# A change to a kernel

A Trainium2 kernel in raw Bass. Each change is traced through the code before it is run; then its result is given, and at the end why.

## The inputs

From the reference program:

~~~python
kernel_name = 'mk_audio_tower_d1_tok_aud1d512_r4_b42581'
~~~

The reference program's inputs, by name, type and shape:

~~~text
x: float32 [32, 120000]
L0_attn_nu: float32 [128]
L0_attn_theta: float32 [128]
L0_attn_gamma_real: float32 [128]
L0_attn_gamma_imag: float32 [128]
L0_ffn_Wr: float32 [128, 8]
L0_ffn_W1: float32 [8, 128, 512]
L0_ffn_b1: float32 [8, 512]
L0_ffn_W2: float32 [8, 512, 128]
L0_ffn_b2: float32 [8, 128]
~~~

## The kernel

This version passes the check below. Parts that the changes do not touch are left out, as marked.

~~~python
from contextlib import ExitStack
import numpy as np
import concourse.bass as bass
from concourse import mybir
ALU = mybir.AluOpType
ACT = mybir.ActivationFunctionType
AX = mybir.AxisListType
F32 = mybir.dt.float32
F16 = mybir.dt.float16
I32 = mybir.dt.int32
U16 = mybir.dt.uint16
P = 128
D = 128
# ... lines 14 to 17 left out
L = 120
LAST = FRAMES - (CHUNKS - 1) * L
HB = ROWS // 2
COLS = HB * CHUNKS
PADDED = L * CHUNKS
EPS = 1e-5
E, F, CAP = 8, 512, 1024
FC = F // P
GROUPS = ((0, 32), (32, 64), (64, 128))
# ... lines 27 to 30 left out
TALLY = 120
# ... lines 32 to 35 left out
SLOT_TILES = CAP // P
PAIRS = E // 2
# ... lines 38 to 44 left out
TURN = RING * SLOTS
# ... lines 46 to 48 left out
PIECE = 5
# ... lines 50 to 54 left out
END_BANKS = (6, 7, 0, 1)
BUSY_AT_START, BUSY_AT_ENDS, BUSY_AT_PRODUCTS = 8, 10, 14
TWO_PI = 2 * np.pi
C1 = 6.28125
C2 = float(np.float32(int((TWO_PI - C1) * 2**21) / 2**21))
C3 = float(np.float32(TWO_PI - C1 - C2))
MAGIC = 1.5 * 2.0**23
PI_IN = 3.1415925
def constants():
    k, t = np.arange(D)[:, None].astype(np.float64), np.arange(D)[None, :].astype(np.float64)
    scale = np.full((D, 1), np.sqrt(2.0 / D))
    scale[0, 0] = np.sqrt(1.0 / D)
    basis = (scale * np.cos(np.pi * (2.0 * t + 1.0) * k / (2.0 * D))).astype(np.float32)
    p = np.arange(P)
    times = np.concatenate([np.arange(L + 1), np.arange(L - 1, -1, -1)])
    group = (p[:, None] % E == p[None, :] % E).astype(np.float32)
    block = np.arange(2 * P).reshape(2, P).T
    base = (block // CHUNKS) * FRAMES + (block % CHUNKS) * L
    unit = np.append(4.0 ** np.arange(ROUNDS - 1, -1, -1), 0.0)
    trials = (unit[:, None] * np.array([1, 2, 3, 0]) - np.array([0, 0, 0.5, 0])).reshape(-1)
    units = np.repeat(unit, 3)
    parts = {
        "identity": np.eye(P),
        "times": np.tile(times, (P, 1)),
        "basis_t": basis.T,
        "ones": np.ones((P, P)),
# ... lines 81 to 87 stand in the diff
        "units": np.tile(units, (P, 1)),
    }
    table, at = [], {}
    n = 0
    for name, a in parts.items():
        a = np.ascontiguousarray(a, np.float32) if a.dtype != np.float32 else a
# ... lines 94 to 96 left out
    return np.concatenate(table, axis=1), at
def half_constants():
    p = np.arange(P)
    same = (p[:, None] == p[None, :]).astype(np.float16)
    in_front = (p[:, None] == p[None, :] - 1).astype(np.float16)
    last_to_first = ((p[:, None] == P - 1) & (p[None, :] == 0)).astype(np.float16)
    parts = {
        "slots": np.tile(np.arange(CAP), (P, 1)),
        "group": p[:, None] % E == p[None, :] % E,
        "before": p[:, None] < p[None, :],
# ... lines 107 to 112 stand in the diff
        at[name] = (n, n + a.shape[1])
        n += a.shape[1]
    return np.concatenate([a.astype(np.float16) for a in parts.values()], axis=1), at
class Steps:
    def __init__(self, eng):
        self.eng, self.n, self.base = eng, 0, 0
    def one(self):
        self.n += 1
        return 1
    def all(self):
        return self.base + self.n
    def loop(self, start, end, per, peel=False):
        at = self.n
        first = start
        if peel:
            yield start
            assert self.n == at + per, (self.n - at, per)
            first = start + 1
        with self.eng.Fori(first, end) as i:
# ... lines 132 to 141 left out
def columns(i, step, first, count):
    if isinstance(i, int):
        return slice(i * step + first, i * step + first + count)
    return bass.ds(i * step + first, count)
def due(value):
    return not isinstance(value, int) or value > 0
def build(nc, x, nu, theta, gamma_r, gamma_i, Wr, W1, b1, W2, b2, out):
# ... lines 149 to 152 left out
    zeros_dram = nc.inline_tensor(np.zeros((HB, D - TAIL), np.float32), name="zeros").ap()
# ... lines 154 to 160 left out
    with ExitStack() as ctx:
        def sb(name, shape, dt=F32):
            return ctx.enter_context(nc.sbuf_tensor(name, shape, dt))
        const = sb("const", [P, NC1])
        cut = {n: const[:, a:b] for n, (a, b) in at.items()}
        wr_c = sb("wr_c", [P, E])
# ... lines 167 to 179 left out
        xin_all = sb("xin", [P, 2, HB, D])
        xin = xin_all[0:L].rearrange("p s (a f) d -> p s a (f d)", f=2)
# ... lines 182 to 202 left out
        b2_all = sb("b2_all", [P, E, D])
        wr_all = sb("wr_all", [P, D, E])
        wr_squares = wr_all[:, 0:HB, :]
        b1_rows = sb("b1_rows", [E * FC, P])
        par_rows = b1_rows[0:4, :]
        b1_cols = sb("b1_cols", [P, E * FC])
        free = {"hid": [hid_all[:, :, :].rearrange("p a b -> p (a b)"), 0],
                "xn": [xn_all[:, :, :].rearrange("p a b -> p (a b)"), 0],
                "xin": [xin_all[:, :, :, :].rearrange("p a b c -> p (a b c)"), 0],
                "setup": [setup[:, :, :].rearrange("p a b -> p (a b)"), 0]}
        def take(where, words):
            region, n = free[where]
            free[where][1] = n + words
            assert n + words <= region.shape[1], where
            return region[:, n:n + words]
        TB = 2 * E
        found = take("hid", E * SLOT_TILES * D).rearrange("p (a b) -> p a b", b=D)
        adds = take("hid", E * SLOT_TILES * D).rearrange("p (a b) -> p a b", b=D)
        take("xn", SEG)
        seen = take("xn", SEG)
        take("xn", 2 * FC * 512 - 2 * SEG)
        acts = xn_all[:, :, :].rearrange("p a b -> p (a b)")[:, 0:2 * FC * 512].rearrange(
            "p (s f n) -> p s f n", s=2, f=FC)
        gone = take("xn", TB * L).rearrange("p (a b) -> p a b", b=L)
        normed_at = free["xn"][1]
        work = [take("xn", TB * L) for _ in range(4)]
        upper, lower = (work[0].bitcast(U16)[:, n * SEG:(n + 1) * SEG] for n in range(2))
        marks = [seen.bitcast(U16)[:, n * SEG:(n + 1) * SEG] for n in range(2)]
        tallied = [seen.bitcast(F16)[:, n * SEG:(n + 1) * SEG] for n in range(2)]
        marks_act = work[1].bitcast(U16)[:, 0:SEG]
        marked_off, numbered = (
            room.bitcast(F16)[:, 0:2 * TB * L].rearrange("p (g k c l) -> p g k c l", g=PAIRS, k=2, l=L)
            for room in (work[0], work[2]))
        keep = take("xin", 4 * L).bitcast(F16).rearrange("p (a b) -> p a b", b=L)
        rank = take("xn", TB * (L + 2) // 2).bitcast(F16).rearrange("p (a b) -> p a b", b=L + 2)
        half_const = take("setup", half_table.shape[1] // 2).bitcast(F16)
        half = {n: half_const[:, a:b] for n, (a, b) in half_at.items()}
        onehot = ring_all[:, :, :, :].rearrange("p a b c -> p (a b c)")[:, 0:2 * CAP].bitcast(F16).rearrange(
            "p (s a b) -> p s a b", s=2, a=2)
        steps = take("xin", TB * (L + 2) // 2).bitcast(F16).rearrange("p (a b) -> p a b", b=L + 2)
        sc = sb("sc", [P, 16])
        delta, wanted_below = sc[:, 3:4], sc[:, 9:10]
        wanted = sb("wanted", [P, PAIRS, 2])
        shared = sb("shared", [P, PAIRS, 4])
        trial = sb("trial", [P, 2, 4])
        prefix = trial[:, 0, 3:4]
        passed = sb("passed", [P, 3])
        spread = sb("spread", [P, 2, E])
        spread_in = sb("spread_in", [P, 3, E])
        bounds = sb("bounds", [P, 2, TB])
        peaks = take("xin", P)
        peaks_of_expert = take("xin", P)
        scores, parts, weight = (take("setup", E * SLOT_TILES).rearrange("p (e m) -> p e m", m=SLOT_TILES)
                                 for _ in range(3))
# ... lines 257 to 265 stand in the diff
        banks = ctx.enter_context(nc.psum_tensor("banks", [P, 8, 512], F32))
        def offsets_bank(pair):
# ... lines 268 to 273 stand in the diff
            return ctx.enter_context(nc.semaphore(name))
        const_in = sem("const_in")
        early_in = sem("early_in")
        banks_zeroed = sem("banks_zeroed")
# ... lines 278 to 298 left out
        dve_own = sem("dve_own")
# ... lines 300 to 355 left out
        spread_in_ready = sem("spread_in_ready")
        spread_done = sem("spread_done")
        totals_ready = sem("totals_ready")
        offsets_ready = sem("offsets_ready")
# ... lines 360 to 365 stand in the diff
        shifted_ready = sem("shifted_ready")
        keep_ready = sem("keep_ready")
        steps_ready = sem("steps_ready")
        rstd3_ready = sem("rstd3_ready")
# ... lines 370 to 385 left out
        rows_out = [sem(f"rows_out{part}") for part in range(2)]
# ... lines 387 to 391 left out
        def out_rows(h, c, rows):
            return bass.AP(out.tensor, c * (L * D) + h * HB * FRAMES * D, [[D, rows], [FRAMES * D, HB], [1, D]])
        R_, ANG, RED, SIN, COS, Q = (setup[:, n, 0:NT] for n in range(6))
        KPAD = setup[:, 0, 0:L - 1 + P]
        def fill(queue, h, i, slot, whole=False):
# ... lines 397 to 401 left out
            for first in range(0, L, SHIFTS):
                zeros = 0 if whole else first
                queue.dma_start(lags[first:first + SHIFTS, slot, :, zeros:L, :].rearrange("p g t w -> p g (t w)"), bass.AP(
                    toeplitz.tensor,
                    i * (TURN * REACH) + (slot * RING * REACH + (L - SHIFTS - first + zeros) * WOVEN),
                    [[WEAVES * REACH * WOVEN, SHIFTS], [REACH * WOVEN, RING // WOVEN], [1, (L - zeros) * WOVEN]])
                    ).then_inc(ring_in[slot], 16)
        def move_ends(queue, h, g, parts=(0, 1)):
            first, end = GROUPS[g]
            queue.wait_ge(e_copied, 8 * h + end // 16)
            for ri in parts:
                queue.dma_start(e2[first:end, ri, HB:COLS],
                                ends[ri:97 + ri:32, first // 16:end // 16, :, 0:COLS - HB]).then_inc(e_moved[g], 16)
        block = ctx.enter_context(nc.Block())
        @block.sync
        def _(sp):
            sp.dma_start(const[:, 0:EYE], const_dram[:, 0:EYE]).then_inc(const_in, 16)
            step = ring_all[:, 0, 0, :].ap[0][0]
            def shifted_kernels(piece):
                first = piece * PIECE
# ... lines 422 to 430 left out
            def weights(e, slot):
                sp.dma_start(w1_ring[:, slot], bass.AP(W1.tensor, e * (D * F) + slot * D * F,
                                                       [[F, D], [1, F]])).then_inc(weights_in[slot], 16)
                sp.dma_start(w2_ring[:, slot], bass.AP(W2.tensor, e * (D * F) + slot * D * F,
                                                       [[D, P], [P * D, FC], [1, D]])).then_inc(weights_in[slot], 16)
# ... lines 436 to 439 left out
            for h in range(2):
# ... lines 441 to 469 left out
                sp.dma_start(xin[last_pair, 1, :, 0:D + TAIL], tail).then_inc(x_in[1], 16)
# ... lines 471 to 476 left out
                def move_states(g):
                    first, end = GROUPS[g]
                    sp.wait_ge(s_ready, 2 * (3 * h + g + 1))
                    for ri in range(2):
                        sp.dma_start(xn[L + ri:L + ri + 1, first:end, :], s2[first:end, ri, :]).then_inc(s_moved[g], 16)
# ... lines 482 to 506 left out
                def store_rows(c):
                    rows = LAST if c == CHUNKS - 1 else L
                    sp.dma_start(out_rows(h, c, rows), hid[0:rows, HB * c:HB * (c + 1), :]).then_inc(rows_out[c // 4], 16)
# ... lines 510 to 521 left out
            for part in range(2):
                sp.wait_ge(rows_out[part], 64 * 2)
# ... lines 524 to 531 left out
        def _(act):
# ... lines 533 to 539 left out
            act.activation(R_, cut["times"], ACT.Exp, scale=par[:, 5:6]).then_inc(decay_ready, 1)
# ... lines 541 to 553 left out
            for h in range(2):
# ... lines 555 to 631 left out
                def raw_logits(c):
                    it = c + CHUNKS * h
                    act.wait_ge(l_part, 4 * it + 4)
                    rows = LAST if c == CHUNKS - 1 else L
                    act.activation(far[:, c * L + h * PADDED:c * L + rows + h * PADDED],
                                   banks[:, logit_bank(c), 0:rows], ACT.Copy).then_inc(raw_copied, 1)
                def keys(n, first, end):
                    valid = FRAMES if end == CHUNKS else end * L
                    part = far[:, PADDED + first * L:PADDED + valid]
                    act.wait_ge(far_copied, CHUNKS + end)
                    act.activation(part, part, ACT.Identity, bias=bound[:, 2:3], scale=-1.0).then_inc(far_ready, 1)
# ... lines 643 to 689 left out
            for n, name in enumerate(("base_high", "base_low")):
                act.activation(rank[:, :, L + n:L + n + 1].rearrange("p (e h) a -> p h (e a)", h=2),
                               cut[name].unsqueeze(2).broadcast_to([P, 2, E]), ACT.Copy).then_inc(base_ready, 1)
            act.wait_ge(b1_turned, 1)
            act.activation(b1_cols[:, :], banks[:, 2, 0:E * FC], ACT.Copy).then_inc(b1_ready, 1)
# ... lines 695 to 708 left out
            def gelus(n):
# ... lines 710 to 712 left out
                for f in range(FC):
                    if g == 0 and f == FC - 1:
                        turned(n + 1)
                    act.wait_ge(up_ready, FC * n + f + 1)
                    act.activation(acts[:, g, f], banks[:, 1 + f, :], ACT.Gelu,
                                   bias=b1_cols[:, FC * e + f:FC * e + f + 1]).then_inc(gelu_ready, 1)
            def weights_of(first, end):
                act.wait_ge(score_ready, end)
                act.activation(parts[:, first:end, :], scores[:, first:end, :], ACT.Exp).then_inc(weight_ready, end - first)
# ... lines 722 to 748 left out
        def _(pe):
# ... lines 750 to 756 left out
            pe.transpose(banks[:, 2, 0:4], par_rows, cut["identity"][0:4, 0:4]).then_inc(params_turned, 1)
            def turn_scales(h, c):
# ... lines 759 to 761 left out
                pe.transpose(banks[:, logit_bank(c), P:P + L],
                             wide[:, c % 2, :, :].rearrange("p b e -> p (b e)"),
                             cut["identity"][0:L, 0:L]).then_inc(scales_turned, 1)
            for h in range(2):
                def turn(n, G, cc, x1):
# ... lines 767 to 773 left out
                    for i in range(4):
                        a, f = i // 2, i % 2
                        mm = pe.transpose(spread_rows[:, a, f], xin[:, n // 4, 2 * (n % 4) + a, f * D:(f + 1) * D],
                                          cut["identity"][0:L, 0:L].rearrange("p (q j) -> p q j", q=2))
                    mm.then_inc(xt_ready, 1)
                def dct(n, G):
# ... lines 780 to 787 left out
                    for i in range(4):
                        mm = pe.matmul(banks[0:L, 2 + n % 4, i * D:(i + 1) * D], xt[:, n % 2, i, :],
                                       cut["basis_t"], start=True, stop=True)
                    mm.then_inc(h_ready, 1)
# ... lines 792 to 808 left out
                if h == 0:
# ... lines 810 to 812 left out
                    pe.matmul(banks[:, 6, 0:E], cut["ones"], wr_c[:, :], start=True, stop=True).then_inc(wr_sum, 1)
# ... lines 814 to 820 left out
                if h == 0:
# ... lines 822 to 824 left out
                    for n, src in enumerate((ANG, RED)):
                        pe.transpose(banks[0:L, 6 + n, 0:D], src[:, L + 1:NT],
                                     cut["identity"]).then_inc(turned_tables, 1)
# ... lines 828 to 835 left out
                for r in range(8):
                    if r >= 4 or due(8 * h):
                        pe.wait_ge(e_copied, 8 * h + max(r - 3, 0))
                    first, end = next(group for group in GROUPS if 16 * r < group[1])
                    for i in range(4):
                        for j in range(4):
                            k = first + (end - first) // 4 * j + 4 * (r - first // 16) + i
                            mm = pe.matmul(banks[32 * j:32 * j + 2, END_BANKS[r % 4], i * COLS:(i + 1) * COLS - HB],
                                           state_w[:, k, :], xn[0:L, k, 0:COLS - HB], start=True, stop=True)
                    mm.then_inc(e_ready, 1)
                def products(i):
                    for n in range(8):
# ... lines 848 to 852 left out
                        for q in range(4):
                            mm = pe.matmul(banks[0:L, 2 + n % 4, q * COLS:(q + 1) * COLS],
# ... lines 855 to 857 left out
                        mm.then_inc(y_ready, 1)
# ... lines 859 to 863 left out
                for i in range(D // TURN):
                    pe.wait_ge(s_moved[min(i, 2)], 32 * (h + 1))
                    products(i)
                    if h == 0 and i == 0:
                        pe.wait_ge(squares_ready, 1)
                        pe.wait_ge(e_copied, 8)
                        pe.matmul(banks[:, 7, 0:1], wr_squares[:, :, :].rearrange("p b e -> p (b e)"),
                                  cut["ones"][:, 0:1], start=True, stop=True).then_inc(bound_sum, 1)
                def turn2(n, c):
# ... lines 873 to 875 left out
                    for j in range(4):
                        mm = pe.transpose(banks[:, n % 2, j * L:(j + 1) * L], hid[:, c * HB + 4 * j + n, :],
                                          cut["identity"][0:L, 0:L])
                    mm.then_inc(t2_ready, 1)
                def logits(n, c):
# ... lines 881 to 884 left out
                    for j in range(4):
                        mm = pe.matmul(banks[32 * j:32 * (j + 1), logit_bank(c), 0:L],
                                       wr_place[:, n, :, :].rearrange("p a b -> p (a b)"), xt[:, n % 2, j, :],
                                       start=n == 0, stop=n == 3)
                    mm.then_inc(l_part, 1)
# ... lines 890 to 892 left out
                for c in range(CHUNKS):
                    for n in range(4):
                        if n < 3:
                            turn2(n + 1, c)
                        elif c + 1 < CHUNKS:
# ... lines 898 to 907 left out
            pe.transpose(banks[:, 2, 0:E * FC], b1_rows[:, :],
                         cut["identity"][0:E * FC, 0:E * FC]).then_inc(b1_turned, 1)
            for phase in range(2):
                for i in turns(pe, 0, ROUNDS if phase else FIRST_ROUNDS):
                    for t in range(2):
                        pe.wait_ge(mark_ready, 2 * i + (2 * FIRST_ROUNDS * phase + t + 1))
                        for n in range(TURNS_OF_TALLY):
                            for j in range(4):
                                first = (4 * n + j) * TALLY
                                mm = pe.matmul(banks[32 * j:32 * (j + 1), 4, t * TALLY:(t + 1) * TALLY],
                                               half["group"][:, 0:32], tallied[t][:, first:first + TALLY],
                                               start=n == 0, stop=n == TURNS_OF_TALLY - 1)
                    mm.then_inc(tally_ready, 1)
                    pe.wait_ge(count_ready, i + (FIRST_ROUNDS * phase + 1))
                    pe.wait_ge(count_act, i + (FIRST_ROUNDS * phase + 1))
                    pe.matmul(banks[:, 4, 2 * TALLY:2 * TALLY + 3], cut["group"], counts[:, 0:3],
                              start=True, stop=True).then_inc(count_spread, 1)
            pe.wait_ge(spread_in_ready, 1)
            pe.matmul(banks[:, 5, 0:E], cut["ones"], spread_in[:, 0, :], start=True, stop=True).then_inc(spread_done, 1)
            def offsets(pair):
# ... lines 928 to 930 left out
                pe.matmul(into[:, 0:8], half["before"],
                          numbered[:, pair, :, :, L - 1:L].rearrange("p k c a -> p (k c a)"), start=True, stop=False)
                pe.matmul(into[:, 1:8:2], half["ones"], last[:, 0], start=False, stop=True)
                pe.matmul(into[:, 8:10], half["ones"], last[:, 0, 0], start=True, stop=False)
                pe.matmul(into[:, 8:10], half["ones"], last[:, 1, 0], start=False, stop=True).then_inc(offsets_ready, 1)
            def differences(pair):
# ... lines 937 to 941 left out
                pe.matmul(into, half["steps"], ranked.rearrange("p a b -> p (a b)"), start=True, stop=False)
                pe.matmul(into.rearrange("p (e h t) -> p h e t", h=2, t=L + 2)[:, 1], half["wrap"],
                          ranked.rearrange("p (e h) t -> p h e t", h=2)[:, 0], start=False, stop=True
                          ).then_inc(shifted_ready, 1)
            def ranks(e, q):
                if q == 0:
                    pe.wait_ge(onehot_ready, e + 1)
# ... lines 949 to 960 stand in the diff
                    pe.wait_ge(ft_copied, n)
                for m in range(4):
                    mm = pe.transpose(banks[:, 0, m * P:(m + 1) * P], normed[:, n // 2 % 2, 4 * (n % 2) + m, :],
                                      cut["identity"])
                mm.then_inc(ft_ready, 1)
            def up(n):
# ... lines 967 to 969 left out
                pe.wait_ge(ft_copied, n + 1)
                for f in range(FC):
                    if g == 0 and f == FC - 1:
                        ffn_turn(n + 1)
                    if n:
                        pe.wait_ge(gelu_ready, FC * (n - 1) + f + 1)
                    pe.matmul(banks[:, 1 + f, :], w1_ring[:, e % 2, f * P:(f + 1) * P], xt_all[:, g],
# ... lines 977 to 984 stand in the diff
                for m in range(4):
                    for f in range(FC):
                        mm = pe.matmul(banks[:, 5 + g, m * D:(m + 1) * D], acts[:, g, f, m * P:(m + 1) * P],
                                       w2_ring[:, e % 2, f, :], start=f == 0, stop=f == FC - 1)
                mm.then_inc(down_ready, 1)
            for pair in range(PAIRS):
                if pair == 2:
                    pe.wait_ge(peak_ready, 1)
                    pe.matmul(banks[:, 4, 0:P], cut["group"], peaks, start=True, stop=True).then_inc(peak_spread, 1)
                if pair == 3:
                    pe.wait_ge(sum_ready, 1)
                    pe.matmul(banks[:, 4, P:P + 1], cut["group"], sc[:, 4:5], start=True, stop=True).then_inc(sum_spread, 1)
                    pe.wait_ge(spread_in_ready, 2)
                    pe.matmul(banks[:, 4, 2 * P:2 * P + 2 * E], cut["ones"],
                              spread_in[:, 1:3, :].rearrange("p a b -> p (a b)"),
                              start=True, stop=True).then_inc(spread_done, 1)
# ... lines 1001 to 1017 stand in the diff
                down(2 * e + 1)
        @block.vector
        def _(dve):
            own = Steps(dve)
# ... lines 1022 to 1031 left out
            dve.tensor_scalar(ANG, cut["times"], par[:, 1:2], None, ALU.mult).then_inc(dve_own, own.one())
            for n, (dst, quarter) in enumerate(((RED, 0.0), (ANG, 0.25))):
                dve.wait_ge(dve_own, own.all())
                dve.tensor_scalar(Q, ANG, float(1 / TWO_PI), quarter, ALU.mult, ALU.add).then_inc(dve_own, own.one())
# ... lines 1036 to 1038 left out
                for part in (C1, C2, C3):
                    dve.wait_ge(dve_own, own.all())
                    dve.scalar_tensor_tensor(dst, Q, -part, src, ALU.mult, ALU.add).then_inc(dve_own, own.one())
                    src = dst
                if n:
                    dve.wait_ge(dve_own, own.all())
                    dve.tensor_scalar(dst, dst, float(np.pi / 2), None, ALU.add).then_inc(dve_own, own.one())
# ... lines 1046 to 1053 left out
            def moments(slots, ready, with_mean):
                dve.wait_ge(dve_own, own.all())
                mean0, sq0, mean1, sq1 = (stats[:, slots, :, n] for n in (1, 2, 4, 5))
                diff, total, var, mean_sum = (small[:, slots, n, :] for n in range(4))
                dve.tensor_tensor(diff, mean0, mean1, ALU.subtract).then_inc(dve_own, own.one())
# ... lines 1059 to 1065 left out
                dve.tensor_tensor(var, diff, total, ALU.add).then_inc(ready, slots.stop - slots.start)
            def scaled(h, c):
# ... lines 1068 to 1070 left out
                rows = LAST if c == CHUNKS - 1 else L
                part = far[:, c * L + h * PADDED:c * L + rows + h * PADDED]
                dve.tensor_tensor(part, part, banks[:, logit_bank(c), P:P + rows], ALU.mult).then_inc(far_copied, 1)
# ... lines 1074 to 1091 left out
            def kernel_tables():
# ... lines 1093 to 1106 left out
                dve.scalar_tensor_tensor(SIN[:, 0:N1], ANG[:, 0:N1], par[:, 2:3], Q[:, 0:N1],
                                         ALU.mult, ALU.subtract).then_inc(kernel_ready, 1)
# ... lines 1109 to 1130 left out
            for h in range(2):
# ... lines 1132 to 1196 left out
                def states(g, levels=range(3)):
                    part = slice(*GROUPS[g])
# ... lines 1199 to 1215 left out
                def add_products(i, late_states=()):
                    for n in range(8):
# ... lines 1218 to 1220 left out
                        rows = hid[:, :, bass.ds(i * TURN + 4 * n, 4)]
                        dve.tensor_tensor(rows, rows, banks[0:L, 2 + n % 4, :].rearrange("p (k n) -> p n k", k=4),
# ... lines 1223 to 1243 left out
                def rows_moments(first, end):
                    if due(end - 2 + CHUNKS * h):
                        dve.wait_ge(rstd2_ready, end - 2 + CHUNKS * h)
                    moments(slice(first % 2, first % 2 + end - first), var2_ready, False)
# ... lines 1248 to 1263 left out
                if h:
                    dve.memset(sc[:, 6:7], TIMES * SEG / 2.0).then_inc(dve_own, own.one())
                    dve.memset(wanted_below, TIMES * (CAP - 0.5)).then_inc(dve_own, own.one())
# ... lines 1267 to 1271 left out
                    dve.tensor_copy(sc[:, 8:9], sc[:, 14:15].bitcast(U16)[:, 1:2]).then_inc(dve_own, own.one())
                    dve.wait_ge(dve_own, own.all())
                    dve.tensor_scalar(trial[:, 1, :], cut["trials"][:, 4 * SKIPPED:4 * SKIPPED + 4], sc[:, 8:9], None,
                                      ALU.add).then_inc(trials_ready, 1)
            scaled(1, CHUNKS - 1)
            def nearest_of_partitions():
                dve.tensor_reduce(sc[:, 0:1], far, AX.X, ALU.min).then_inc(dve_own, own.one())
                dve.wait_ge(dve_own, own.all())
                dve.tensor_scalar(peaks, cut["identity"], sc[:, 0:1], -1.0, ALU.mult, ALU.mult).then_inc(peak_ready, 1)
            def nearest_of_experts():
                dve.wait_ge(peak_spread, 1)
                dve.tensor_tensor(peaks_of_expert, banks[:, 4, 0:P], cut["other_group"], ALU.add).then_inc(dve_own, own.one())
                dve.wait_ge(dve_own, own.all())
                dve.tensor_reduce(sc[:, 1:2], peaks_of_expert, AX.X, ALU.max).then_inc(dve_own, own.one())
# ... lines 1286 to 1288 left out
            def softmax_scales():
                dve.wait_ge(sum_spread, 1)
                dve.reciprocal(sc[:, 5:6], banks[:, 4, P:P + 1]).then_inc(dve_own, own.one())
                dve.tensor_scalar(spread_in[:, 1, :], cut["first_of_expert"], sc[:, 11:12], None, ALU.mult
                                  ).then_inc(dve_own, own.one())
                dve.wait_ge(dve_own, own.all())
                dve.tensor_scalar(spread_in[:, 2, :], cut["first_of_expert"], sc[:, 5:6], None, ALU.mult
# ... lines 1296 to 1298 left out
            for phase, source in enumerate((upper, lower)):
                def count_round(i, k):
# ... lines 1301 to 1306 left out
                    dve.tensor_reduce(counts[:, 0:2], banks[:, 4, 0:2 * TALLY].rearrange("p (t n) -> p t n", t=2),
                                      AX.X, ALU.add).then_inc(count_ready, 1)
                    dve.wait_ge(count_spread, turn - phase)
                    dve.scalar_tensor_tensor(passed[:, :], banks[:, 4, 2 * TALLY:2 * TALLY + 3], wanted_below,
                                             cut["units"][:, columns(i, 6, 3 * k, 3)], ALU.is_lt, ALU.mult,
                                             accum_out=delta).then_inc(dve_own, own.one())
                    dve.wait_ge(dve_own, own.all())
                    dve.tensor_scalar(trial[:, 1 - k, :], cut["trials"][:, columns(i, 8, 4 * (k + 1), 4)],
# ... lines 1315 to 1322 left out
                if phase == 0:
# ... lines 1324 to 1328 left out
                    dve.tensor_copy(trial[:, 0, :], cut["trials"][:, 0:4]).then_inc(dve_own, own.one())
# ... lines 1330 to 1334 left out
            dve.tensor_scalar(spread_in[:, 0, :], cut["first_of_expert"], sc[:, 15:16], None, ALU.mult
                              ).then_inc(spread_in_ready, 1)
            def mark(e):
                if e > 1:
                    dve.wait_ge(row_ready, 2 * e - 2)
                for part in range(2):
                    ins = dve.tensor_scalar(onehot[:, e % 2, part, :], half["slots"],
                                            bounds[:, 1, 2 * e + part:2 * e + part + 1], None, ALU.is_ge)
                ins.then_inc(onehot_ready, 1)
            def extract(pair):
                cols = slice(4 * pair, 4 * pair + 4)
                both = lambda a: a.rearrange("p (e h) l -> p e (h l)", h=2)
                flat = lambda a: a.rearrange("p k c l -> p (k c l)")
                cutoff = banks[:, 5, 2 * pair:2 * pair + 2].unsqueeze(2).broadcast_to([P, 2, 2 * L])
# ... lines 1349 to 1354 stand in the diff
                dve.wait_ge(offsets_ready, pair + 1)
                by_expert = lambda a: a.rearrange("p (e h) -> p e h", h=2)
                below_in_front, equal_in_front, below_in_all = (
                    banks[:, offsets_bank(pair), 16 * pair + a:16 * pair + b] for a, b in ((0, 4), (4, 8), (8, 10)))
                left = wanted[:, pair, :].unsqueeze(2).broadcast_to([P, 2, 2])
                dve.tensor_scalar(wanted[:, pair, :], below_in_all, -1.0, float(CAP), ALU.mult, ALU.add
# ... lines 1361 to 1365 left out
                dve.tensor_tensor(by_expert(bounds[:, 0, cols]), left, by_expert(shared[:, pair, :]), ALU.subtract
# ... lines 1367 to 1376 left out
                    dve.tensor_copy(spread[:, :, :].rearrange("p a b -> p (a b)"),
                                    banks[:, 4, 2 * P:2 * P + 2 * E]).then_inc(dve_own, own.one())
                dve.wait_ge(dve_own, own.all())
                dve.tensor_tensor(rank[:, cols, 0:L], numbered[:, pair, 0], numbered[:, pair, 1], ALU.add
# ... lines 1381 to 1402 stand in the diff
                for m in range(SLOT_TILES):
                    ins = dve.bn_stats(fstats[:, m, :], found[:, e * SLOT_TILES + m, :])
                ins.then_inc(dve_own, own.one())
# ... lines 1406 to 1410 left out
                dve.tensor_tensor(diff, mean0, mean1, ALU.subtract).then_inc(dve_own, own.one())
# ... lines 1412 to 1421 left out
                dve.tensor_scalar(rstd.bitcast(I32), diff.bitcast(I32), -0.5, float(0x5f3759df), ALU.mult, ALU.add
# ... lines 1423 to 1433 left out
            def score_of_found(e):
# ... lines 1435 to 1437 left out
                for m in range(SLOT_TILES):
                    ins = dve.scalar_tensor_tensor(adds[:, e * SLOT_TILES + m, :], found[:, e * SLOT_TILES + m, :],
                                                   mean[:, m:m + 1], wr_all[:, :, e], ALU.subtract, ALU.mult,
# ... lines 1441 to 1445 left out
                dve.tensor_tensor(score, score, spread[:, 0, e:e + 1].broadcast_to([P, SLOT_TILES]),
                                  ALU.subtract).then_inc(score_ready, 1)
            def answer(e, g):
                dve.wait_ge(down_ready, 2 * e + g + 1)
                dve.tensor_tensor(adds[:, e * SLOT_TILES + 4 * g:e * SLOT_TILES + 4 * g + 4, :],
                                  banks[:, 5 + g, :].rearrange("p (m d) -> p m d", m=4),
                                  b2_all[:, e:e + 1, :].broadcast_to([P, 4, D]), ALU.add).then_inc(down_copied, 1)
                if g == 0:
                    dve.wait_ge(weight_ready, e + 1)
                    dve.tensor_tensor(weight[:, e, :], parts[:, e, :],
                                      spread[:, 1, e:e + 1].broadcast_to([P, SLOT_TILES]), ALU.mult).then_inc(dve_own, own.one())
                    dve.wait_ge(dve_own, own.all())
                dve.wait_ge(down_copied, 2 * e + g + 1)
                dst = adds[:, e * SLOT_TILES + 4 * g:e * SLOT_TILES + 4 * g + 4, :]
                if e:
                    dve.tensor_tensor(dst, dst, weight[:, e, 4 * g:4 * g + 4].unsqueeze(2).broadcast_to([P, 4, D]),
# ... lines 1462 to 1472 left out
            for pair in range(PAIRS - 1):
                if pair == 2:
                    nearest_of_partitions()
# ... lines 1476 to 1487 stand in the diff
                if e == 1:
                    score_of_found(1)
# ... lines 1490 to 1497 stand in the diff
                    score_of_found(4)
# ... lines 1499 to 1507 stand in the diff
            pool.memset(powers[:, :], -0.5).then_inc(powers_ready, 1)
            for h in range(2):
                pool.memset(far[:, FRAMES + h * PADDED:PADDED + h * PADDED], FAR).then_inc(pads_ready, 1)
            pool.wait_ge(powers_ready, 1)
            for h in range(2):
# ... lines 1513 to 1515 left out
                def tiles(cc, slot, factors_done, factors_due, shifts_done, shifts_due):
                    it = 2 * cc + (slot + CHUNKS * h)
                    last_tiles = bass.ds(cc * (2 * HB) + (HB * slot + ACT_END), HB - ACT_END)
                    scale, shift = (small[:, slot, n, ACT_END:HB].unsqueeze(2).broadcast_to([L, HB - ACT_END, D])
# ... lines 1520 to 1536 left out
                if h == 0:
                    pool.wait_ge(mu_ready, 3)
                    for level in range(2):
# ... lines 1540 to 1544 left out
                        pool.tensor_tensor(mu_parts[:, 2:4], mu[:, level, 1:3], real.broadcast_to([P, 2]),
                                           ALU.mult).then_inc(powers_of_mu, 1)
                        pool.wait_ge(powers_of_mu, 5 * level + 2)
                        pool.tensor_tensor(mu[:, level + 1, 0:1], mu_parts[:, 0:1], mu_parts[:, 1:2],
                                           ALU.subtract).then_inc(powers_of_mu, 1)
# ... lines 1550 to 1578 left out
            rows = out.rearrange("b f d -> (b f) d")
            def find(n):
                e, m = n // SLOT_TILES, n % SLOT_TILES
                if m % 4 == 0:
                    pool.wait_ge(index_ready, 2 * e + m // 4 + 1)
# ... lines 1584 to 1628 left out
~~~

## The check

Each version is built for the chip and then run in the instruction-level simulator with its race detector on. The run must end, and the outputs must be finite and agree with the reference within bounds. A version can fail by a data race, a semaphore race, a deadlock, NaN or inf, wrong values, a read of memory that it has not written, or a refusal by the build. The simulator fills memory that was never written with NaN and refuses most reads of bytes that still belong to an earlier tile.

## Change 1, to the kernel above

~~~diff
--- before.py
+++ after.py
@@ -81,7 +81,9 @@
         "group": group,
         "other_group": (group - 1) * 3e38,
         "first_of_expert": (p[:, None] == np.arange(E)[None, :]),
-        "slot_numbers": p[:, None] + P * np.arange(SLOT_TILES)[None, :],
+        "slots_back": L + (P + 1) * (p[:, None] + P * np.arange(SLOT_TILES)[None, :]),
+        "least": np.where(p < L, -1.0, -2.0 * CAP)[:, None],
+        "most": np.where(p < L, 0.0, 2.0 * CAP)[:, None],
         "base_high": base // P,
         "base_low": base % P,
         "trials": np.tile(trials, (P, 1)),
@@ -107,6 +109,7 @@
         "ones": np.ones((P, P)),
         "steps": same - in_front,
         "wrap": -last_to_first,
+        "weigh": np.where(p < L, 1.0, np.where(p == L, -P, -1.0))[:, None] * np.array([1.0, 0.0]),
     }
     at, n = {}, 0
     for name, a in parts.items():
@@ -257,9 +260,7 @@
         counts = sb("counts", [P, 4])
         normed = xn_all[:, :, :].rearrange("p a b -> p (a b)")[
             :, normed_at:normed_at + 2 * SLOT_TILES * D].rearrange("p (s m d) -> p s m d", s=2, m=SLOT_TILES)
-        marked = take("xin", 4 * L).rearrange("p (a b) -> p a b", b=L)
-        place = sb("place", [P, 3, 4])
-        base2 = sb("base2", [P, 4, 2])
+        marked = take("xin", 4 * P).bitcast(F16).rearrange("p (q n) -> p q n", q=2)[0:L + 2]
         index = sb("index", [P, E * SLOT_TILES], I32)
         fstats = take("xn", SLOT_TILES * 6).rearrange("p (m n) -> p m n", m=SLOT_TILES)
         fsmall = take("xn", 3 * 7 * SLOT_TILES).rearrange("p (s n m) -> p s n m", s=3, n=7)
@@ -268,6 +269,9 @@
             return 0 if pair < PAIRS - 1 else 5
         def rank_bank(e, q):
             return 6 if q and e < E - 1 else 7
+        def places(e, q):
+            first = 64 + 8 * e + 4 * q if e < E - 1 else 0
+            return banks[:, 5 if e < E - 1 else 7, first:first + 4]
         def logit_bank(c):
             return 4 + c % 4
         def sem(name):
@@ -360,6 +364,8 @@
         onehot_ready = sem("onehot_ready")
         row_ready = sem("row_ready")
         row_used = sem("row_used")
+        marked_ready = sem("marked_ready")
+        place_ready = sem("place_ready")
         index_ready = sem("index_ready")
         rank_ready = sem("rank_ready")
         base_ready = sem("base_ready")
@@ -949,12 +955,19 @@
                     pe.wait_ge(steps_ready, e // 2 + 1)
                 if e:
                     pe.wait_ge(row_used, 2 * e + q - (0 if q and e == E - 1 else 1))
+                if q and e == E - 1:
+                    pe.wait_ge(index_ready, 2 * e + q)
+                for part in range(2):
+                    mm = pe.matmul(banks[0:L + 2, rank_bank(e, q), :], steps[:, 2 * e + part, :],
+                                   onehot[:, e % 2, part, 4 * q * P:4 * (q + 1) * P],
+                                   start=part == 0, stop=part == 1)
+                mm.then_inc(row_ready, 1)
+            def place(e, q):
+                pe.wait_ge(marked_ready, 2 * e + q + 1)
                 for m in range(4):
-                    for part in range(2):
-                        mm = pe.matmul(banks[:, rank_bank(e, q), m * (L + 2):(m + 1) * (L + 2)],
-                                       onehot[:, e % 2, part, (4 * q + m) * P:(4 * q + m + 1) * P],
-                                       steps[:, 2 * e + part, :], start=part == 0, stop=part == 1)
-                mm.then_inc(row_ready, 1)
+                    mm = pe.matmul(places(e, q)[:, m:m + 1], marked[:, q, m * P:(m + 1) * P],
+                                   half["weigh"][0:L + 2, 0:1], start=True, stop=True)
+                mm.then_inc(place_ready, 1)
             def ffn_turn(n):
                 pe.wait_ge(norm_ready, n + 1)
                 if n:
@@ -977,8 +990,8 @@
                               start=True, stop=True).then_inc(up_ready, 1)
             def down(n):
                 e, g = n // 2, n % 2
-                if n == 1:
-                    pe.wait_ge(row_used, 2 * E - 2)
+                if n == 0:
+                    pe.wait_ge(index_ready, 2 * E - 2)
                 pe.wait_ge(gelu_ready, FC * (n + 1))
                 if n > 1:
                     pe.wait_ge(down_copied, n - 1)
@@ -1001,17 +1014,28 @@
                     ffn_turn(0)
                 offsets(pair)
                 differences(pair)
-                for e in (2 * pair, 2 * pair + 1):
-                    if e < E - 1:
-                        for q in range(2):
-                            ranks(e, q)
+                ranks(2 * pair, 0)
+                ranks(2 * pair, 1)
+                place(2 * pair, 0)
+                if pair < PAIRS - 1:
+                    ranks(2 * pair + 1, 0)
+                    place(2 * pair, 1)
+                    ranks(2 * pair + 1, 1)
+                    place(2 * pair + 1, 0)
+                    place(2 * pair + 1, 1)
+                else:
+                    place(2 * pair, 1)
             for e in range(E):
                 up(2 * e)
                 if e == 0:
                     ranks(E - 1, 0)
                 up(2 * e + 1)
+                if e == 2:
+                    place(E - 1, 0)
                 if e == 3:
                     ranks(E - 1, 1)
+                if e == 4:
+                    place(E - 1, 1)
                 down(2 * e)
                 if e < E - 1:
                     ffn_turn(2 * e + 2)
@@ -1349,6 +1373,8 @@
                 for kind, compare in enumerate((ALU.is_lt, ALU.is_equal)):
                     dve.tensor_tensor(both(marked_off[:, pair, kind]), both(gone[:, cols]), cutoff, compare
                                       ).then_inc(dve_own, own.one())
+                if 0 < pair < PAIRS - 1:
+                    number(2 * pair - 1, 1)
                 dve.wait_ge(dve_own, own.all())
                 dve.tensor_tensor_scan(flat(numbered[:, pair]), keep[:, :, :].rearrange("p a b -> p (a b)"),
                                        flat(marked_off[:, pair]), 0.0, ALU.mult, ALU.add).then_inc(totals_ready, 1)
@@ -1381,22 +1407,17 @@
                                   ).then_inc(rank_ready, 1)
                 for e in (2 * pair, 2 * pair + 1):
                     mark(e)
-            def choose(e, halves=(0, 1)):
-                for q in halves:
-                    dve.wait_ge(row_ready, 2 * e + q + 1)
-                    rows = banks[:, rank_bank(e, q), 0:4 * (L + 2)].rearrange("p (m t) -> p m t", m=4)
-                    dve.tensor_tensor(marked[:, :, :], rows[:, :, 0:L],
-                                      cut["slot_numbers"][:, 4 * q:4 * q + 4].unsqueeze(2).broadcast_to([P, 4, L]),
-                                      ALU.is_le).then_inc(dve_own, own.one())
-                    dve.tensor_copy(base2[:, :, :], rows[:, :, L:L + 2]).then_inc(row_used, 1)
-                    dve.wait_ge(dve_own, own.all())
-                    dve.wait_ge(row_used, 2 * e + q + 1)
-                    dve.tensor_reduce(place[:, 0, :], marked[:, :, :], AX.X, ALU.add).then_inc(dve_own, own.one())
-                    dve.scalar_tensor_tensor(place[:, 1, :], base2[:, :, 0], float(P), base2[:, :, 1],
-                                             ALU.mult, ALU.add).then_inc(dve_own, own.one())
-                    dve.wait_ge(dve_own, own.all())
-                    dve.tensor_tensor(index[:, e * SLOT_TILES + 4 * q:e * SLOT_TILES + 4 * q + 4], place[:, 0, :],
-                                      place[:, 1, :], ALU.add).then_inc(index_ready, 1)
+            def choose(e, q):
+                dve.wait_ge(row_ready, 2 * e + q + 1)
+                dve.tensor_tensor(marked[:, q, :], half["slots"][0:L + 2, 4 * q * P:4 * (q + 1) * P],
+                                  banks[0:L + 2, rank_bank(e, q), :], ALU.subtract).then_inc(row_used, 1)
+                dve.wait_ge(row_used, 2 * e + q + 1)
+                dve.tensor_scalar(marked[:, q, :], marked[:, q, :], cut["least"][0:L + 2], cut["most"][0:L + 2],
+                                  ALU.max, ALU.min).then_inc(marked_ready, 1)
+            def number(e, q):
+                dve.wait_ge(place_ready, 2 * e + q + 1)
+                dve.tensor_tensor(index[:, e * SLOT_TILES + 4 * q:e * SLOT_TILES + 4 * q + 4], places(e, q),
+                                  cut["slots_back"][:, 4 * q:4 * q + 4], ALU.add).then_inc(index_ready, 1)
             def moments_of_found(e):
                 slot = e % 3
                 dve.wait_ge(found_in[e], 128)
@@ -1476,12 +1497,25 @@
                 extract(pair)
                 if pair == 2:
                     nearest_of_experts()
-                choose(2 * pair)
-                choose(2 * pair + 1)
+                first, second = 2 * pair, 2 * pair + 1
+                choose(first, 0)
+                if pair == 0:
+                    number(first, 0)
+                choose(first, 1)
+                if pair:
+                    number(first, 0)
+                choose(second, 0)
+                number(first, 1)
+                choose(second, 1)
+                number(second, 0)
             softmax_scales()
+            number(E - 3, 1)
             moments_of_found(0)
             extract(PAIRS - 1)
-            choose(E - 2)
+            choose(E - 2, 0)
+            choose(E - 2, 1)
+            number(E - 2, 0)
+            number(E - 2, 1)
             moments_of_found(1)
             score_of_found(0)
             for e in range(E):
@@ -1490,8 +1524,9 @@
                     moments_of_found(2)
                 if e == 2:
                     score_of_found(2)
-                    choose(E - 1, (0,))
+                    choose(E - 1, 0)
                     moments_of_found(3)
+                    number(E - 1, 0)
                 if e == 3:
                     score_of_found(3)
                     moments_of_found(4)
@@ -1499,9 +1534,11 @@
                 answer(e, 0)
                 answer(e, 1)
                 if e == 3:
-                    choose(E - 1, (1,))
+                    choose(E - 1, 1)
                 if e >= 3 and e + 2 < E:
                     moments_of_found(e + 2)
+                    if e == 3:
+                        number(E - 1, 1)
                     score_of_found(e + 2)
         @block.gpsimd
         def _(pool):
~~~

### Trace

1. The hunks in order.
   - Constants: `slot_numbers` goes; `slots_back` [P,8], `least` [P,1] and `most` [P,1] arrive, plus fp16 `weigh` [P,2].
   - Buffers: `marked` becomes fp16 [122,2,512] from `xin`; `place` and `base2` go. `places` is bank 5, columns 64+8e+4q, or bank 7, columns 0:4, for e=7.
   - Semaphores: `marked_ready` and `place_ready`.
   - PE: `ranks` is turned round to [122,512] and its last call waits on `index_ready`; `place` is new; `down(0)` waits on `index_ready` 14 in place of `down(1)` on `row_used` 14; the pair loop and expert loop are reordered.
   - DVE: `choose` is split into `choose` and `number`; a `number` sits inside `extract`; the call order is new.

2. Space and layout. `xin` holds 2·16·128 = 4096 words; the printed takes are 480+976+128+128+512 = 2224. The half table grows by 2 columns and stays even, so `// 2` is exact: 1024 slots + 5·128 + 2 = 1666, or 833 words. The `setup` region has at least 6·241 = 1446 words; the printed takes reach 833+192 = 1025. `const` grows by 2 words while 20 go. The total semaphore count is not printed, and two more are added to it.

3. Does the arithmetic agree with the old form? Row t of the bank holds rank(t) for slot s. `choose` writes s − rank, then max −1 and min 0: 0 when rank ≤ s, −1 otherwise, for integer ranks. Weighted by 1, the 120 rows give count − 120. Row 120 gives −128·(s − base_high) and row 121 gives −(s − base_low). The total is count − 120 + 128·base_high + base_low − 129·s. `slots_back` adds 120 + 129·s, leaving exactly the old `place[:,0] + place[:,1]`.

4. Precision. For rows 120 and 121, s − base_high lies between about −239 and 1023, inside both the ±2048 clamp and fp16's exact integers. A large s − rank may round in fp16 but keeps its sign before the clamp, and cannot reach 65504 with about 30,000 frames. −128 is exact in fp16. The products and 120 + 129·1023 = 132,087 are exact in fp32.

5. Legality. `ranks`: stationary `steps[:, 2*e+part, :]` is [128,122], moving is [128,512], output 122 × 512 fp32, exactly one bank; `start=part == 0` opens one group that the next matmul ends. `place`: stationary [122,128], moving [122,1], K=122 on both sides. `choose` has one PSUM input and a 2-byte SBUF output; its two pointer scalars are both fp32, so of the same dtype, as the Trainium skill's Vector page requires of two [P,1] scalars. `number` has one PSUM input and one SBUF input.

6. Is `marked[:, q]` overwritten while PE still reads it? Pair 0: `choose(0,0)`, `number(0,0)`, `choose(0,1)`, `choose(1,0)`, `number(0,1)`, `choose(1,1)`, `number(1,0)`. Half 0 is rewritten after `place_ready` 1, half 1 after 2. Pair 1: `number(1,1)`, which waits for `place_ready` 4, sits in `extract(1)` before `choose(2,1)`. Pair 2 has `number(3,1)` likewise; pair 3 is excluded there, but `number(E - 3, 1)` after `softmax_scales()` waits for 12. Expert 7 follows both numbers of expert 6. Each overwrite has its wait. Between the two DVE instructions of `choose` stands `wait_ge(row_used, 2e+q+1)`.

7. Rank banks. `ranks(1,0)` refills bank 7 after `row_used` 1, `ranks(1,1)` bank 6 after 2, `ranks(6,0)` after 11, `ranks(7,0)` bank 7 after 13. `ranks(7,1)` shares bank 7 with `ranks(7,0)` and with `places(7,0)`: it waits for `row_used` 15 and `index_ready` 15, the latter from `number(7,0)`. `place(7,0)` overwrites columns 0:4 only after `marked_ready` 15, which follows the read of that bank.

8. One-hot reuse. `mark(e)` waits for `row_ready` 2e−2, which is `ranks(e−2,1)` complete. Each `ranks` still increments once, so 16 in all.

9. Bank 5 contents. Cutoffs stay at columns 0:8, pair 3's offsets at 48:58, places at 64:120. A place matmul's `start=True` clears bits, not data, by the Trainium skill's PSUM page, and no group is open in bank 5 when one is issued: the offsets groups are contiguous on PE. `down(0)` writes the whole bank 0:512 and now waits for `index_ready` 14, after `number(6,1)`. Bank 6 for `down(1)` follows, since index 14 implies `row_used` 14.

10. Can PE write bank 5 while DVE reads it? `choose(1,0)` raises `marked_ready` to 3 and so releases `place(1,0)` (columns 72:76), while `number(0,1)` reads 68:72; nothing orders these two. `extract(1)` likewise reads cutoff columns 2:4 beside `place(1,1)`. The bytes are always disjoint. The Trainium skill's PSUM page warns that silicon reports a collision for PE write against DVE read in one bank and quadrant, disjoint columns included. Whether the check judges by bytes or by bank is not printed. The kernel already pairs raw logits at 0:L and turned scales at P:P+L in one `logit_bank(c)`, read by different engines, but the waits of `turn_scales` are left out. This stays open as the main risk.

11. Deadlock over the first trips: PE runs `ranks(0,0)`, `ranks(0,1)` (no `row_used` wait at e=0), `place(0,0)` on `marked_ready` 1. DVE's `choose(0,0)` supplies it before `number(0,0)` waits. Next `ranks(1,0)` needs `row_used` 1, `place(0,1)` needs mark 2, `ranks(1,1)` needs `row_used` 2, `place(1,0)` mark 3, `place(1,1)` mark 4: all supplied earlier than DVE's matching number. `number(5,1)` needs the last place of pair 2, ahead of everything PE does for pair 3.

12. Deadlock at the tail. `down(0)` needs index 14: DVE reaches `number(6,1)` before any `answer`, and `place(6,1)` precedes `up(0)` on PE. DVE e=2: `choose(7,0)`, `moments_of_found(3)`, `number(7,0)`; PE reaches `place(7,0)` after `up(5)`, needing moments of expert 2 and `down_copied` 2, both earlier on DVE. PE e=3: `ranks(7,1)` needs index 15, met. DVE `choose(7,1)` after both answers of e=3, then `moments_of_found(5)`, then `number(7,1)`; PE reaches `place(7,1)` after `up(9)`, fed by `moments_of_found(4)`. Expert 7's moments come later, at e=5. No cycle appears.

13. Counts. The 16 `number` calls run in expert and half order, so the Pool queue's `index_ready` 2e+m//4+1 still names the right columns.

14. Weighing: arithmetic, buffer reuse and wait cycles all close. The riskiest new accesses are the places in bank 5 beside unordered DVE reads, closed at byte level by `first = 64 + 8 * e + 4 * q` and by `place_ready`. A bank-level conflict test would turn that into B; that is a possibility, not a certainty. The forecast is that the version passes.

Verdict before the run: it passes the check (chance of passing: 72 in 100).

### Result

The version failed with a data race.

~~~text
PsumBankConflict: PSUM bank conflict (core 0): PE WRITE(banks) and the earlier DVE READ(banks) both use PSUM bank 5, partitions 0-31, and nothing orders them: the earlier instruction is DVE instruction #1065 and engine PE is only synchronized with DVE instructions through #1064.
Prior Instruction I-7061 : DVE TensorTensor wait:S[place_ready]>=2 out=[dt.int32@index_set+4:[[64, 128], [1, 4]]] in=[dt.float32@banks_set+2628:[[4096, 128], [1, 4]], dt.float32@const_set+893:[[966, 128], [1, 4]]] op=AluOpType.add  update:S[index_ready]++1
Current Instruction I-4095 :  PE Matmult wait:S[marked_ready]>=3 out=[dt.float32@banks_set+2632:[[4096, 128], [1, 1]]] in=[dt.float16@setup_set+1664:[[2976, 122], [1, 1]], dt.float16@xin_set+3424:[[8192, 122], [1, 128]]] start_tensor_calc=True stop_tensor_calc=True tile_size=(128, 128) tile_position=(0, 0) 
~~~

## Trying a fix

Step 10 left this open. `number(0,1)`, DVE #1065, reads bank 5 while `place(1,0)` needs only `marked_ready` 3, reached at #1064. Each `place` must await the preceding `number`; cutoff reads in `extract` must follow the last `place`.

~~~diff
--- before.py
+++ after.py
@@ -965,4 +965,6 @@
             def place(e, q):
                 pe.wait_ge(marked_ready, 2 * e + q + 1)
+                if e or q:
+                    pe.wait_ge(index_ready, 2 * e + q)
                 for m in range(4):
                     mm = pe.matmul(places(e, q)[:, m:m + 1], marked[:, q, m * P:(m + 1) * P],
@@ -1371,9 +1373,9 @@
                 flat = lambda a: a.rearrange("p k c l -> p (k c l)")
                 cutoff = banks[:, 5, 2 * pair:2 * pair + 2].unsqueeze(2).broadcast_to([P, 2, 2 * L])
+                if 0 < pair < PAIRS - 1:
+                    number(2 * pair - 1, 1)
                 for kind, compare in enumerate((ALU.is_lt, ALU.is_equal)):
                     dve.tensor_tensor(both(marked_off[:, pair, kind]), both(gone[:, cols]), cutoff, compare
                                       ).then_inc(dve_own, own.one())
-                if 0 < pair < PAIRS - 1:
-                    number(2 * pair - 1, 1)
                 dve.wait_ge(dve_own, own.all())
                 dve.tensor_tensor_scan(flat(numbered[:, pair]), keep[:, :, :].rearrange("p a b -> p (a b)"),
~~~

Places and numbers now alternate strictly. Cutoff reads follow `number(1,1)` or `number(3,1)`, hence the last place, and precede the next `marked_ready`. Every `number` awaited by PE needs only a place and ranks issued earlier on PE, so no cycle appears, and no count changes. The left-out waits of `offsets(3)` likely follow the cutoff reads through `totals_ready`. A hidden fault in the ScalarE order around expert 7 remains the main risk, and a modest one. Chance of passing: 84 in 100.

The patched version passed the check.

The run confirms the bank-5 order under the check; it was not run on a chip. The patch cures the fault but gives up the overlap of a `place` with the preceding `number`. Some waits, as for `place(0,1)`, were already met; calling each `number` before the next `choose`, and still ahead of the cutoff reads, would also order these accesses, but was not run. "needs only a place and ranks" is false: `number(6,0)` also follows `softmax_scales()` and `moments_of_found(0)`. `offsets(3)` rested on left-out lines.

## Why change 1 failed

The rule comes from the message and from the Trainium skill's PSUM page: conflicts go by bank and quadrant, not by byte. Before the change the pair loop's rank matmuls wrote banks 6 and 7, refilled after `row_used`, and the places were summed in SBUF, so no such matmul touched bank 5.

A run on a chip can go wrong when the two overlap: that page records `PSUM_COLLISION` and wrong read data for PE write against VectorE read, disjoint columns included.

The trace in hindsight. Step 10 said that nothing orders the pair, then left the case open because "whether the check judges by bytes or by bank is not printed". The wording of the check indeed does not say, but the PSUM page says that disjoint columns collide, so the pair should have been counted as a conflict.

The comparison with `logit_bank(c)` could not support the bet, since the waits of `turn_scales` are left out, as the step itself says. Step 14's "closed at byte level by `first = 64 + 8 * e + 4 * q`" closed nothing under that rule.

Step 10 also missed further pairs: from pair 1 on, `choose(first, 1)` releases `place(first, 1)` before `number(first, 0)` reads bank 5, and in pairs 0 to 2 `choose(second, 1)` releases `place(second, 1)` ahead of `number(second, 0)`. The wait for `index_ready` covers these too. The second item it named, `place(1,1)` beside the cutoff reads of `extract(1)`, was a real conflict as well, and `place(3,1)` beside the cutoff reads of `extract(2)`, which it did not name, was the same. In the patched version `number(1,1)` and `number(3,1)` come before those reads.

To carry over. Any two accesses by different engines to one PSUM bank and quadrant must be ordered, whichever comes first; disjoint columns do not help. Here each PE write has to be ordered after the earlier VectorE reads of the bank, and a semaphore raised before a read does not order that read.
